# A change to a kernel

A Trainium2 kernel in raw Bass. Each change is traced through the code before it is run; then its result is given, and at the end why.

## The inputs

From the reference program:

~~~python
kernel_name = 'mk_recurrent_d2_jaxref_r8_695a0a'
~~~

The reference program's inputs, by name, type and shape:

~~~text
L0_attn_x: float32 [8, 512, 128]
L0_attn_Wq: float32 [128, 128]
L0_attn_Wk: float32 [128, 128]
L0_attn_Wv: float32 [128, 128]
L0_attn_Wo: float32 [128, 128]
L0_attn_bo: float32 [128]
L0_attn_gamma: float32 [128]
L0_attn_beta: float32 [128]
L0_ffn_router_w: float32 [8, 128]
L0_ffn_w1: float32 [8, 512, 128]
L0_ffn_b1: float32 [8, 512]
L0_ffn_w2: float32 [8, 128, 512]
L0_ffn_b2: float32 [8, 128]
L1_attn_Wqkv: float32 [384, 128]
L1_attn_bqkv: float32 [384]
L1_attn_Wd: float32 [128, 128]
L1_attn_bd: float32 [128]
L1_ffn_w_g: float32 [128, 8]
L1_ffn_c_fc: float32 [8, 128, 512]
L1_ffn_c_proj: float32 [8, 512, 128]
~~~

## The kernel

This version passes the check below. Parts that the changes do not touch are left out, as marked.

~~~python
from contextlib import ExitStack
from itertools import count
import concourse.bass as bass
import numpy as np
from concourse import mybir
P = 128
B, L, D = 8, 512, 128
T = B * L
NT = T // P
LT = L // P
E, H = 8, 512
HC = H // P
NH = 16
# ... lines 14 to 22 stand in the diff
ROWS = len(K_PARTS) * HD
EPS = 1e-5
BIG = -2.0 ** 100
F32 = mybir.dt.float32
BF16 = mybir.dt.bfloat16
# ... lines 28 to 30 left out
AX_X = mybir.AxisListType.X
STAGES = count()
class Chain:
    def __init__(self, eng, sem):
        self.eng, self.sem, self.n = eng, sem, 0
    def __call__(self, ins):
        self.n += 1
        ins.then_inc(self.sem, 1)
        self.eng.wait_ge(self.sem, self.n)
def tensors(nc, ctx):
    sems, stage = [], next(STAGES)
    def sb(name, shape, dt=F32):
        return ctx.enter_context(nc.sbuf_tensor(name, shape, dt))
    def sem(name):
        sems.append(nc.alloc_semaphore(f"{name}_{stage}"))
        return sems[-1]
# ... lines 47 to 52 left out
def normalise(nc, name, x_dram, x, xn, xnT, ident, bank):
    G = LT
    with ExitStack() as ctx:
        sb, sem = tensors(nc, ctx)
# ... lines 57 to 60 left out
        dve_done, xn_ready = sem(name + "dve_done"), sem(name + "xn_ready")
        turned, copied = sem(name + "turned"), sem(name + "copied")
        var_ready, std_ready = sem(name + "var_ready"), sem(name + "std_ready")
        block = ctx.enter_context(nc.Block())
        @block.sync
        def _(sp):
            if x_dram is not None:
                for g in range(B):
                    sp.dma_start(x[:, g * G:(g + 1) * G, :],
                                 x_dram[g].rearrange("(t p) d -> p t d", p=P)).then_inc(x_in[g], 16)
        @block.vector
        def _(dve):
            link = Chain(dve, dve_done)
            for g in range(B):
                s = slice(g * G, (g + 1) * G)
# ... lines 76 to 83 left out
                nc.vector.tensor_scalar(rstd[:, s], mv[:, s, 1], EPS, None, ALU.add).then_inc(var_ready, 1)
            for g in range(B):
                dve.wait_ge(std_ready, g + 1)
                s = slice(g * G, (g + 1) * G)
                link(nc.vector.reciprocal(rstd[:, s], rstd[:, s]))
                for t in range(g * G, (g + 1) * G):
                    last = nc.vector.tensor_scalar(xn[:, t, :], x[:, t, :], mv[:, t, 0:1], rstd[:, t:t + 1],
                                                   ALU.subtract, ALU.mult)
                last.then_inc(xn_ready, 1)
        @block.tensor
        def _(pe):
            for g in range(B):
                pe.wait_ge(xn_ready, g + 1)
                if g >= 2:
                    pe.wait_ge(copied, g - 1)
                for t in range(G):
                    last = nc.tensor.transpose(bank[g % 2][:, t * P:(t + 1) * P], xn[:, g * G + t, :], ident[:, :])
                last.then_inc(turned, 1)
        @block.scalar
        def _(act):
            for g in range(B):
                act.wait_ge(var_ready, g + 1)
                nc.scalar.activation(rstd[:, g * G:(g + 1) * G], rstd[:, g * G:(g + 1) * G], ACT.Sqrt).then_inc(std_ready, 1)
            for g in range(B):
                act.wait_ge(turned, g + 1)
                nc.scalar.copy(xnT[:, g * L:(g + 1) * L], bank[g % 2][:, :]).then_inc(copied, 1)
def linear_attention(nc, xn, xnT, s, w, ident, bank):
    with ExitStack() as ctx:
        sb, sem = tensors(nc, ctx)
        wk, wqv, wo = sb("wk", [P, D]), sb("wqv", [P, 2, D]), sb("wo", [P, D])
        rows = sb("rows", [P, 3, D])
# ... lines 115 to 127 left out
        out_mm, out_read, dve_done = sem("out_mm"), sem("out_read"), sem("attn_dve_done")
        block = ctx.enter_context(nc.Block())
        ps_k, ps_qv, ps_kT, ps_qT, ps_c, ps_o = bank[0], (bank[1], bank[2]), bank[3], bank[4], bank[5], bank[6]
        @block.sync
        def _(sp):
            for dst, src in ((wk[:, :], w["Wk"]), (wqv[:, 0, :], w["Wq"]), (wqv[:, 1, :], w["Wv"]), (wo[:, :], w["Wo"])):
                sp.dma_start(dst, src).then_inc(w_in, 16)
            for i, n in enumerate(("bo", "gamma", "beta")):
                sp.dma_start(rows[:, i, :], w[n].rearrange("(a d) -> a d", a=1).broadcast_to([P, D])).then_inc(w_in, 16)
# ... lines 137 to 185 left out
        def _(act):
            for b in range(B):
# ... lines 188 to 191 left out
                nc.scalar.activation(ek[:, :], ps_k[:, :], ACT.Exp, bias=neg_kmax[:, 0:1],
                                     accum_out=ksum[:, 0:1]).then_inc(k_exp, 1)
# ... lines 194 to 211 left out
                nc.scalar.copy(eqT[:, :], ps_qT[:, :]).then_inc(q_copied, 1)
# ... lines 213 to 215 left out
        def _(dve):
            link = Chain(dve, dve_done)
            def row(i):
                return rows[:, i:i + 1, :].broadcast_to([P, LT, D])
            def maxima(b):
                dve.wait_ge(k_mm, b + 1)
                nc.vector.tensor_reduce(neg_kmax[:, :], ps_k[:, :], AX_X, ALU.max, negate=True).then_inc(k_max, 1)
# ... lines 223 to 230 left out
            for b in range(B):
# ... lines 232 to 247 left out
                nc.vector.tensor_scalar(cw[:, :], ps_c[:, P:2 * P], rk[:, 0:1], float(D) ** -0.5, ALU.mult,
                                        ALU.mult).then_inc(cw_copied, 1)
# ... lines 250 to 264 left out
            nc.vector.tensor_scalar(rstd[:, :], mv[:, :, 1], EPS, None, ALU.add).then_inc(var_ready, 1)
# ... lines 266 to 275 left out
def gate(nc, name, xnT, wg_dram, capacity, cwT_dram, const, bank):
    with ExitStack() as ctx:
        sb, sem = tensors(nc, ctx)
# ... lines 279 to 290 left out
        before = sb(name + "before", [P, 2, E, NT])
        w_in, logits_mm, oh_ready = sem(name + "w_in"), sem(name + "logits_mm"), sem(name + "oh_ready")
        gap_ready, gap_exp, dve_done = sem(name + "gap_ready"), sem(name + "gap_exp"), sem(name + "dve_done")
        ranks_mm, cw_ready, cw_turned = sem(name + "ranks_mm"), sem(name + "cw_ready"), sem(name + "cw_turned")
        cw_copied, cw_out = sem(name + "cw_copied"), sem(name + "cw_out")
        block = ctx.enter_context(nc.Block())
        iota8, ones, upper, ident = const["iota8"], const["ones"], const["upper"], const["ident"]
        @block.sync
        def _(sp):
            sp.dma_start(wg[:, :], wg_dram).then_inc(w_in, 16)
            sp.wait_ge(cw_copied, 1)
            for h in range(2):
                sp.dma_start(cwT_dram.rearrange("(h e) (t p) -> h (e t) p", h=2, p=P)[h],
                             cwT[:, h, :]).then_inc(cw_out, 16)
            sp.wait_ge(cw_out, 32)
# ... lines 306 to 323 left out
        def _(act):
            act.wait_ge(gap_ready, 1)
            nc.scalar.activation(gap[:, :], gap[:, :], ACT.Exp).then_inc(gap_exp, 1)
        @block.vector
        def _(dve):
# ... lines 329 to 365 left out
            nc.vector.tensor_tensor(cw[:, :, :], cw[:, :, :], cw2[:, :, :], ALU.add).then_inc(cw_ready, 1)
            dve.wait_ge(cw_turned, 1)
            nc.vector.tensor_copy(cwT[:, :, :].rearrange("p h q -> p (h q)"), bank[3][:, 0:2 * P]).then_inc(cw_copied, 1)
def experts(nc, name, xnT, acc, w1_dram, w2_dram, b1_dram, b2_dram, cwT_dram, bank):
    NC = T // L
    with ExitStack() as ctx:
        sb, sem = tensors(nc, ctx)
# ... lines 373 to 379 left out
        term = sb(name + "term", [P, 2, L])
        w_in = [sem(f"{name}w_in{i}") for i in range(2)]
        b2_in, up_mm, gelu_done = sem(name + "b2_in"), sem(name + "up_mm"), sem(name + "gelu_done")
        down_mm, term_done, acc_done = sem(name + "down_mm"), sem(name + "term_done"), sem(name + "acc_done")
        bias_mm, acc_set = sem(name + "bias_mm"), sem(name + "acc_set")
        block = ctx.enter_context(nc.Block())
# ... lines 386 to 389 left out
        def _(sp):
            def load(pair, i):
# ... lines 392 to 396 left out
                sp.dma_start(cwb[i][:, :], cwT_dram[bass.ds(e, 1), :].broadcast_to([P, T])).then_inc(w_in[i], 16)
# ... lines 398 to 402 left out
            with sp.Fori(1, E // 2) as pair:
                for i in range(2):
                    sp.wait_ge(down_mm, (pair * 2 + i - 1) * NC)
                    sp.wait_ge(term_done, (pair * 2 + i - 1) * NC)
                    load(pair, i)
        @block.tensor
        def _(pe):
            def up(pair, i, c, first):
                k = (pair * 2 + i) * NC + c
                if c == 0:
                    landed(pe, i, pair)
                for hc in range(HC):
                    if not first:
                        pe.wait_ge(gelu_done, k * HC + (hc + 1 - HC))
                    nc.tensor.matmul(bank[hc][:, :], w1[i][:, hc * P:(hc + 1) * P], xnT[:, c * L:(c + 1) * L],
                                     start=True, stop=True).then_inc(up_mm, 1)
            def down(pair, i, c, first):
                k = (pair * 2 + i) * NC + c
                pe.wait_ge(gelu_done, k * HC + HC)
                if not first:
                    pe.wait_ge(term_done, k - 1)
                for hc in range(HC):
                    last = nc.tensor.matmul(bank[4 + c % 2][:, :], w2[i][:, hc, :], h[c % 2][:, hc, :],
                                            start=(hc == 0), stop=(hc == HC - 1))
                last.then_inc(down_mm, 1)
            def step(pair, i, c, peeled):
# ... lines 429 to 449 left out
            down(E // 2 - 1, 1, NC - 1, False)
        @block.scalar
        def _(act):
            def step(pair, i, c, first):
                k = (pair * 2 + i) * NC + c
                if c == 0 and b1_dram is not None:
                    landed(act, i, pair)
                if not first:
# ... lines 458 to 462 left out
            for i in range(2):
                for c in range(NC):
                    step(0, i, c, i == 0 and c < 2)
            with act.Fori(1, E // 2) as pair:
                for i in range(2):
                    for c in range(NC):
                        step(pair, i, c, False)
        @block.vector
        def _(dve):
            def weigh(pair, i, c, first):
                k = (pair * 2 + i) * NC + c
                if c == 0:
                    landed(dve, i, pair)
                if not first:
                    dve.wait_ge(acc_done, k - 1)
                dve.wait_ge(down_mm, k + 1)
                nc.vector.tensor_tensor(term[:, c % 2, :], bank[4 + c % 2][:, :], cwb[i][:, c * L:(c + 1) * L],
                                        ALU.mult).then_inc(term_done, 1)
            def add(pair, i, c):
                k = (pair * 2 + i) * NC + c
                dve.wait_ge(term_done, k + 1)
                nc.vector.tensor_tensor(acc[:, c * L:(c + 1) * L], acc[:, c * L:(c + 1) * L], term[:, c % 2, :],
                                        ALU.add).then_inc(acc_done, 1)
            def step(pair, i, c, peeled):
                weigh(pair, i, c, peeled and i == 0 and c < 2)
                if c:
                    add(pair, i, c - 1)
                elif i:
                    add(pair, 0, NC - 1)
                elif not peeled:
                    add(pair - 1, 1, NC - 1)
            if b2_dram is None:
                nc.vector.memset(acc[:, :], 0.0).then_inc(acc_set, NC)
            for c in range(NC if b2_dram is not None else 0):
                dve.wait_ge(bias_mm, c + 1)
                nc.vector.tensor_copy(acc[:, c * L:(c + 1) * L], bank[6 + c % 2][:, :]).then_inc(acc_set, 1)
            dve.wait_ge(acc_set, NC)
            for i in range(2):
                for c in range(NC):
                    step(0, i, c, True)
            with dve.Fori(1, E // 2) as pair:
                for i in range(2):
                    for c in range(NC):
                        step(pair, i, c, False)
            add(E // 2 - 1, 1, NC - 1)
class ExpertSteps:
    NC = T // L
    def __init__(self, nc, sb, sem, xnT, acc, w1_dram, w2_dram, cwT_dram, hidden, up_banks, down_bank):
# ... lines 511 to 516 left out
        self.term = sb("step_term", [P, 2, L])
# ... lines 518 to 520 left out
        self.term_done, self.acc_done = sem("step_term"), sem("step_acc")
    def load_expert(self, sp, e):
        if e >= 2:
            sp.wait_ge(self.down_mm, (e - 1) * self.NC)
        sp.dma_start(self.w1[e % 2][:, :], self.w1_dram[e]).then_inc(self.w_in[e % 2], 16)
        sp.dma_start(self.w2[e % 2][:, :, :], self.w2_dram[e].rearrange("(c p) d -> p c d", p=P)).then_inc(self.w_in[e % 2], 16)
    def load_weights(self, sp, k):
        e, c = divmod(k, self.NC)
        if k >= 2:
            sp.wait_ge(self.term_done, k - 1)
        sp.dma_start(self.cwb[k % 2][:, :], self.cwT_dram[e:e + 1, c * L:(c + 1) * L].broadcast_to([P, L])).then_inc(self.cw_in[k % 2], 16)
    def up(self, pe, k):
        e, c = divmod(k, self.NC)
        pe.wait_ge(self.w_in[e % 2], 32 * (e // 2 + 1))
        for hc in range(HC):
            if k >= 1:
                pe.wait_ge(self.gelu_done, (k - 1) * HC + hc + 1)
            self.nc.tensor.matmul(self.up_banks[hc][:, :], self.w1[e % 2][:, hc * P:(hc + 1) * P],
                                  self.xnT[:, c * L:(c + 1) * L], start=True, stop=True).then_inc(self.up_mm, 1)
    def down(self, pe, k):
        e = k // self.NC
        pe.wait_ge(self.gelu_done, (k + 1) * HC)
        if k >= 1:
            pe.wait_ge(self.term_done, k)
        for hc in range(HC):
            last = self.nc.tensor.matmul(self.down_bank[:, :], self.w2[e % 2][:, hc, :], self.h[k % 2][:, hc, :],
                                         start=(hc == 0), stop=(hc == HC - 1))
        last.then_inc(self.down_mm, 1)
    def gelu(self, act, k):
        if k >= 2:
            act.wait_ge(self.down_mm, k - 1)
        for hc in range(HC):
            act.wait_ge(self.up_mm, k * HC + hc + 1)
            self.nc.scalar.activation(self.h[k % 2][:, hc, :], self.up_banks[hc][:, :], ACT.Gelu).then_inc(self.gelu_done, 1)
    def weigh(self, dve, k):
        c = k % self.NC
        dve.wait_ge(self.cw_in[k % 2], 16 * (k // 2 + 1))
        if k >= self.NC + 2:
            dve.wait_ge(self.acc_done, k - self.NC - 1)
# ... lines 560 to 574 stand in the diff
        g = sb(name + "g", [P, 2, LT, P])
        turned, silu_done, prod_done, done = sem(name + "turned"), sem(name + "silu"), sem(name + "prod"), sem(name + "done")
        stored = sem(name + "stored")
        block = ctx.enter_context(nc.Block())
        @block.tensor
        def _(pe):
            for b in range(B):
                if b >= 2:
                    pe.wait_ge(silu_done, b - 1)
                for t in range(LT):
                    last = nc.tensor.transpose(bank[b % 2][:, t * P:(t + 1) * P],
                                               acc[:, (b * LT + t) * P:(b * LT + t + 1) * P], ident[:, :])
                last.then_inc(turned, 1)
        @block.scalar
        def _(act):
            for b in range(B):
                act.wait_ge(turned, b + 1)
                if b >= 2:
                    act.wait_ge(done, b - 1)
                nc.scalar.activation(g[:, b % 2, :, :].rearrange("p t d -> p (t d)"), bank[b % 2][:, :],
                                     ACT.Silu).then_inc(silu_done, 1)
        @block.vector
        def _(dve):
            for b in range(B):
                ts = slice(b * LT, (b + 1) * LT)
                dve.wait_ge(silu_done, b + 1)
                nc.vector.tensor_tensor(g[:, b % 2, :, :], g[:, b % 2, :, :], s[:, ts, :], ALU.mult).then_inc(prod_done, 1)
                dve.wait_ge(prod_done, b + 1)
                nc.vector.tensor_tensor(out[:, ts, :], g[:, b % 2, :, :], x[:, ts, :], ALU.add).then_inc(done, 1)
        @block.sync
        def _(sp):
            if out_dram is not None:
                for b in range(B):
                    sp.wait_ge(done, b + 1)
                    sp.dma_start(out_dram[b].rearrange("(t p) d -> p t d", p=P),
                                 out[:, b * LT:(b + 1) * LT, :]).then_inc(stored, 16)
                sp.wait_ge(stored, 16 * B)
def project_qkv(nc, xnT, w, k_stack, q_stack, vT_dram, v_heads):
    bank = w["bank"]
    with ExitStack() as ctx:
        sb, sem = tensors(nc, ctx)
# ... lines 616 to 618 left out
        part = sb("rot_part", [P, 2, L])
# ... lines 620 to 627 left out
        block = ctx.enter_context(nc.Block())
        PER_ROW = 16 * 4 * len(K_PARTS)
        @block.sync
        def _(sp):
# ... lines 632 to 635 left out
            for b in range(B):
                sp.wait_ge(v_done, b + 1)
                sp.dma_start(vT_dram[:, b * L:(b + 1) * L], v[:, b % 2, :]).then_inc(v_out[b % 2], 16)
                for i, (stack, parts) in enumerate(((q_stack, Q_PARTS), (k_stack, K_PARTS))):
                    sp.wait_ge(split_done, 2 * b + i + 1)
                    for term, p in enumerate(parts):
                        for hh in range(2):
                            sp.dma_start(stack[b, hh, term * HD:(term + 1) * HD].rearrange("d s t -> (d s) t"),
# ... lines 644 to 646 left out
            for b in range(B):
                sp.dma_start(v_heads[b * NH:(b + 1) * NH, :, :],
                             vT_dram.rearrange("(h d) (b t) -> b h d t", h=NH, b=B)[b]).then_inc(v_in, 16)
# ... lines 650 to 653 left out
        def _(pe):
            pe.wait_ge(w_in, 64)
            for b in range(B):
                rhs = xnT[:, b * L:(b + 1) * L]
                if b >= 1:
                    pe.wait_ge(rotated, 2 * b)
                    pe.wait_ge(v_done, b)
                for i in range(5):
                    lhsT = wT[:, i * D:(i + 1) * D] if i < 3 else wsT[:, (i - 3) * D:(i - 2) * D]
                    nc.tensor.matmul(bank[i][:, :], lhsT, rhs, start=True, stop=True).then_inc(mm, 1)
        @block.scalar
        def _(act):
            act.wait_ge(w_in, 64)
            for b in range(B):
# ... lines 668 to 673 left out
                for i in range(2):
                    act.wait_ge(rotated, 2 * b + i + 1)
                    nc.scalar.copy(split[:, i, b % 2, 0, :], qk[:, i, b % 2, :]).then_inc(hi_done, 1)
                for i in range(2):
                    act.wait_ge(rest_done, 2 * b + i + 1)
                    nc.scalar.copy(split[:, i, b % 2, 1, :], rest[:, i, b % 2, :]).then_inc(mid_done, 1)
        @block.vector
        def _(dve):
            dve.wait_ge(w_in, 64)
            for b in range(B):
                dve.wait_ge(mm, 5 * b + 5)
                for i in range(2):
                    d = qk[:, i, b % 2, :]
                    nc.vector.scalar_tensor_tensor(out=d, in0=bank[i][:, :], scalar=bias[:, i:i + 1], in1=rot[:, 0, :],
                                                   op0=ALU.add, op1=ALU.mult)
                    if b or i:
                        dve.wait_ge(rotated, 2 * b + i)
                    nc.vector.scalar_tensor_tensor(out=part[:, i, :], in0=bank[3 + i][:, :], scalar=bias[:, 3 + i:4 + i],
                                                   in1=rot[:, 1, :], op0=ALU.add, op1=ALU.mult).then_inc(part_done, 1)
                    dve.wait_ge(part_done, 2 * b + i + 1)
                    nc.vector.tensor_tensor(d, d, part[:, i, :], ALU.add).then_inc(rotated, 1)
# ... lines 695 to 699 left out
                    dve.wait_ge(mid_done, 2 * b + i + 1)
                    nc.vector.tensor_tensor(split[:, i, b % 2, 2, :], rest[:, i, b % 2, :], split[:, i, b % 2, 1, :],
                                            ALU.subtract).then_inc(split_done, 1)
def solve_attention(nc, A, xnT, acc, w, k_stack, q_stack, max_dram, sum_dram, a_dram):
    bank, big, ident = w["bank"], w["big"], w["ident"]
# ... lines 705 to 716 stand in the diff
        Eoff = shared[:, 0:4 * 3 * 2 * P].rearrange("p (n j h q) -> p n j h q", n=4, j=3, h=2)
        RT = shared[:, 4 * 3 * 2 * P:].rearrange("p (b u q) -> p b u q", b=2, u=LT)
        hidden = [shared[:, i * HC * L:(i + 1) * HC * L].rearrange("p (c t) -> p c t", c=HC) for i in range(2)]
# ... lines 720 to 727 stand in the diff
        masks = sb("masks", [P, 2, P], BF16)
        identb = sb("identb", [P, P], BF16)
        one = sb("one", [P, 32])
        c_in, set_done = sem("solve_c_in"), sem("set_done")
        steps = ExpertSteps(nc, sb, sem, xnT, acc, w["L1_ffn_c_fc"], w["L1_ffn_c_proj"], w["cwT_dram"], hidden,
                            bank[3:7], bank[7])
        with nc.Block() as block:
            @block.sync
            def _(sp):
                sp.dma_start(Rb[:, 0:2, :], w["masks"]).then_inc(c_in, 16)
                for i in range(2):
                    steps.load_expert(sp, i)
                    steps.load_weights(sp, i)
            @block.vector
            def _(dve):
                nc.vector.tensor_copy(identb[:, :], ident[:, :])
                for i in range(2):
                    nc.vector.memset(Qexp[i][:, :, :], 0.0)
                dve.wait_ge(c_in, 16)
# ... lines 747 to 753 stand in the diff
                nc.gpsimd.memset(one[:, HD:HD + 1], 1.0).then_inc(set_done, 1)
                pool.wait_ge(set_done, 1)
        for I in range(-1, LT):
# ... lines 757 to 764 stand in the diff
            def _(sp):
                sp.dma_start(a_dram, A[:, :, :]).then_inc(a_out, 16)
                sp.wait_ge(a_out, 16)
def attend(nc, I, Kst, Qmax, Qexp, k_stack, q_stack, max_dram, sum_dram, mx, mxp, mxT, masks, identb, Ed, Eoff, Apos, one, RT, Rb,
           bank, big):
    now, ahead = I >= 0, I + 1 < LT
    scale = float(HD) ** -0.5
    n_loads = 2 * (1 + 2 * now + ahead)
    keys_now, keys_ahead = (I + 1) * P, (I + 2) * P
    keys = keys_ahead if ahead else keys_now
    with ExitStack() as ctx:
        sb, sem = tensors(nc, ctx)
# ... lines 777 to 783 stand in the diff
        def _(pool):
            for i in range(2):
                if i:
                    pool.wait_ge(ones_set, 2)
                for hh in range(2):
                    nc.gpsimd.memset(Kst[i][64 * hh + 32:64 * hh + 64, :, :], 1.0).then_inc(ones_set, 1)
        @block.sync
        def _(sp):
# ... lines 792 to 794 left out
            def regroup(b):
                sp.wait_ge(sum_out[b % 2], 16 * (b // 2 + 1))
                for u in range(LT):
                    sp.dma_start(Rb[b * NH + 4 * u:b * NH + 4 * u + 4, :, :],
                                 sum_dram[b][:, u, :].rearrange("(g r) q -> g r q", g=4)[:, 0:HD + 1, :]).then_inc(sum_in, 16)
            for b in range(B):
# ... lines 801 to 808 stand in the diff
                    if ahead:
                        sp.wait_ge(max_mm, NH * (b - 1))
                for hh in range(2):
                    r = slice(64 * hh, 64 * hh + ROWS)
                    sp.dma_start(Kst[i][r, :, 0:keys], k_stack[b, hh, :, :, 0:keys]).then_inc(loaded[i], 16)
                    if ahead:
                        sp.dma_start(Qmax[i][r, hh::2, :], q_stack[b, hh, :, :, keys_now:keys_ahead]).then_inc(loaded[i], 16)
                    if now:
                        sp.dma_start(Qexp[i][r, hh::2, :], q_stack[b, hh, :, :, I * P:keys_now]).then_inc(loaded[i], 16)
# ... lines 818 to 823 left out
            if now:
# ... lines 825 to 827 left out
                sp.wait_ge(sum_in, 64 * B)
            if ahead:
                sp.wait_ge(max_copied, 1)
                for b in range(B):
                    for hh in range(2):
                        sp.dma_start(max_dram[b, hh], mxT[b * NH + hh * NSLOT:b * NH + (hh + 1) * NSLOT, :, :]).then_inc(max_out, 16)
                sp.wait_ge(max_out, 16 * 2 * B)
        @block.tensor
        def _(pe):
            def exp_logits(b, s):
                n = b * NSLOT + s
                if n >= 2:
                    pe.wait_ge(exp_done, n - 1)
                for J in range(I + 1):
                    out = big[n % 2][:, J * 2 * P:(J + 1) * 2 * P]
                    last = nc.tensor.matmul(out, Kst[b % 2][:, s, J * P:(J + 1) * P], Qexp[b % 2][:, 2 * s:2 * s + 2, :],
                                            start=True, stop=(J < I), skip_group_check=True)
                last = nc.tensor.matmul(out, identb[:, :], masks[:, 1:2, :].broadcast_to([P, 2, P]), start=False,
                                        stop=True, skip_group_check=True)
                last.then_inc(exp_mm, 1)
            def max_logits(b, s):
                for j in range(2):
                    m = (b * NSLOT + s) * 2 + j
                    if m >= 2:
                        pe.wait_ge(max_done, m - 1)
                    nc.tensor.matmul(bank[4 + m % 2][:, 0:keys_ahead], Qmax[b % 2][:, 2 * s + j, :],
# ... lines 854 to 856 left out
            def sums(b, u):
                n = b * NSLOT + 2 * u
# ... lines 859 to 861 left out
                for J in range(I, -1, -1):
                    for g in range(4):
                        bh = b * NH + 4 * u + g
                        row = (J * BH + bh) * (HD + 1)
                        last = nc.tensor.matmul(bank[6 + b % 2][32 * g:32 * g + 32, u * P:(u + 1) * P],
                                                one[:, :] if J == I else Apos[:, row:row + 32],
                                                Ed[:, bh, :] if J == I else Eoff[:, (n + g // 2) % 4, J, g % 2, :],
                                                start=(J == I), stop=(J == 0), skip_group_check=True)
                last.then_inc(sum_mm, 1)
            for b in range(B):
                pe.wait_ge(loaded[b % 2], 16 * n_loads * (b // 2 + 1))
                for s in range(NSLOT):
# ... lines 874 to 881 left out
            if ahead:
                pe.wait_ge(parts_done, 5)
                pe.wait_ge(max_done, BH)
# ... lines 885 to 888 left out
        def _(act):
            for n in range(B * NSLOT if now else 0):
                b, s = divmod(n, NSLOT)
                act.wait_ge(exp_mm, n + 1)
                if I:
                    if n >= 4:
                        act.wait_ge(sum_mm, n // 2 - 1)
                    nc.scalar.activation(Eoff[:, n % 4, 0:I, :, :].rearrange("p j h q -> p (j h q)"),
                                         big[n % 2][:, 0:I * 2 * P], ACT.Exp, scale=scale)
                nc.scalar.activation(Ed[:, 2 * n:2 * n + 2, :].rearrange("p h q -> p (h q)"),
# ... lines 899 to 905 stand in the diff
                        m = b * NH + h
                        dve.wait_ge(max_mm, m + 1)
                        c = b * NH + (h % 2) * NSLOT + h // 2
                        nc.vector.tensor_reduce(mx[:, 0, c:c + 1], bank[4 + m % 2][:, 0:keys_ahead], AX_X, ALU.max,
                                                negate=True).then_inc(max_done, 1)
# ... lines 911 to 916 left out
            if ahead:
                link = Chain(dve, parts_done)
                dve.wait_ge(max_done, BH)
                link(nc.vector.tensor_copy(mxp[:, 0, :], mx[:, 0, :]))
                link(nc.vector.tensor_tensor(mx[:, 1, :], mx[:, 0, :], mxp[:, 0, :], ALU.subtract))
                link(nc.vector.tensor_copy(mxp[:, 1, :], mx[:, 1, :]))
                link(nc.vector.tensor_tensor(mx[:, 0, :], mx[:, 1, :], mxp[:, 1, :], ALU.subtract))
                link(nc.vector.tensor_copy(mxp[:, 2, :], mx[:, 0, :]))
# ... lines 925 to 1042 stand in the diff
        sb, sem = tensors(nc, ctx)
        wdT, bd, aT = sb("wdT", [P, D]), sb("bd", [P, D]), sb("aT", [P, T])
        x_in = sem("x_in")
        w_in, a_in, mm, read = sem("wd_in"), [sem(f"a_in{b}") for b in range(B)], sem("wd_mm"), sem("wd_read")
        block = ctx.enter_context(nc.Block())
        @block.sync
        def _(sp):
            sp.dma_start(wdT[:, :], w["wdT"]).then_inc(w_in, 16)
            sp.dma_start(bd[:, :], w["bd"].rearrange("(a d) -> a d", a=1).broadcast_to([P, D])).then_inc(w_in, 16)
            for b in range(B):
                sp.dma_start(aT[:, b * L:(b + 1) * L],
                             a_dram.rearrange("(b h) d t -> b (h d) t", b=B)[b]).then_inc(a_in[b], 16)
            sp.dma_start(x[:, :, :].rearrange("p (b t) d -> p b t d", b=B),
                         x_dram.rearrange("b (t p) d -> p b t d", p=P)).then_inc(x_in, 16)
            sp.wait_ge(x_in, 16)
        @block.tensor
        def _(pe):
            pe.wait_ge(w_in, 32)
            for b in range(B):
                pe.wait_ge(a_in[b], 16)
                if b >= 2:
                    pe.wait_ge(read, b - 1)
                for t in range(LT):
                    last = nc.tensor.matmul(bank[b % 2][:, t * P:(t + 1) * P], aT[:, (b * LT + t) * P:(b * LT + t + 1) * P],
                                            wdT[:, :], start=True, stop=True)
                last.then_inc(mm, 1)
        @block.vector
        def _(dve):
            dve.wait_ge(w_in, 32)
            for b in range(B):
                dve.wait_ge(mm, b + 1)
                nc.vector.tensor_tensor(s[:, b * LT:(b + 1) * LT, :], bank[b % 2][:, :].rearrange("p (t d) -> p t d", t=LT),
                                        bd[:, :].rearrange("p (a d) -> p a d", a=1).broadcast_to([P, LT, D]),
                                        ALU.add).then_inc(read, 1)
def program(nc, w, cst, out, dbg=None):
    with ExitStack() as ctx:
        sb, sem = tensors(nc, ctx)
        big = [ctx.enter_context(nc.psum_tensor(f"banks{i}", [P, 1024], F32)) for i in range(4)]
        bank = [big[i // 2][:, (i % 2) * 512:(i % 2 + 1) * 512] for i in range(8)]
        cwT_dram = nc.dram_tensor("cwT_dram", (E, T), F32).ap()
        const = {n: sb(n + "_c", list(cst[n].shape)) for n in ("ident", "upper", "ones", "iota8")}
# ... lines 1084 to 1086 left out
            def _(sp):
                for n, t in const.items():
                    sp.dma_start(t[:, :], cst[n]).then_inc(c_in, 16)
                sp.wait_ge(c_in, 16 * len(const))
        ident = const["ident"]
# ... lines 1092 to 1094 left out
        a_dram = nc.dram_tensor("a_dram", (BH, HD, L), F32).ap()
        k_stack = nc.dram_tensor("k_stack", (B, 2, ROWS, NSLOT, L), BF16).ap()
        q_stack = nc.dram_tensor("q_stack", (B, 2, ROWS, NSLOT, L), BF16).ap()
        max_dram = nc.dram_tensor("max_dram", (B, 2, NSLOT, 3, P), BF16).ap()
        sum_dram = nc.dram_tensor("sum_dram", (B, P, LT, P), F32).ap()
        more = {**w, **cst, "bank": bank, "big": big, "ident": ident, "cwT_dram": cwT_dram}
        with ExitStack() as layer:
            sb, _ = tensors(nc, layer)
            x, xn, s = sb("x", [P, NT, D]), sb("xn", [P, NT, D]), sb("s", [P, NT, D])
            normalise(nc, "n0_", w["L0_attn_x"], x, xn, xnT, ident, bank)
            linear_attention(nc, xn, xnT, s, {n: w["L0_attn_" + n] for n in ("Wq", "Wk", "Wv", "Wo", "bo", "gamma", "beta")},
                             ident, bank)
# ... lines 1107 to 1109 left out
            combine(nc, "c0_", x, s, acc, x, x_dram, ident, bank)
            normalise(nc, "n1_", None, x, xn, xnT, ident, bank)
        gate(nc, "g1_", xnT, w["L1_ffn_w_g"], CAP, cwT_dram, const, bank)
        acc = ctx.enter_context(nc.sbuf_tensor("acc1", [P, T], F32))
        with ExitStack() as layer:
            sb, _ = tensors(nc, layer)
            A = sb("A", [P, HD, L])
            project_qkv(nc, xnT, more, k_stack, q_stack, vT_dram, A)
            solve_attention(nc, A, xnT, acc, more, k_stack, q_stack, max_dram, sum_dram, a_dram)
        with ExitStack() as layer:
# ... lines 1120 to 1122 left out
            combine(nc, "c1_", x, s, acc, x, out, ident, bank)
def _layouts(a):
# ... lines 1125 to 1129 left out
    w["L0_b1T"] = a["L0_ffn_b1"].reshape(E, HC, P).transpose(0, 2, 1)
    for n in ("L1_ffn_w_g", "L1_ffn_c_fc", "L1_ffn_c_proj"):
        w[n] = a[n]
    order = np.arange(D).reshape(NSLOT, 2, HD).transpose(1, 2, 0)
    swap = order[:, [1, 0, *range(2, HD)]].ravel()
# ... lines 1135 to 1143 left out
def _constants():
    i = np.arange(P)
    t = np.arange(L, dtype=np.float32)
    rot = np.zeros((2, HD, NSLOT, 2, L), np.float32)
# ... lines 1148 to 1177 left out
~~~

## The check

Each version is built for the chip and then run in the instruction-level simulator with its race detector on. The run must end, and the outputs must be finite and agree with the reference within bounds. A version can fail by a data race, a semaphore race, a deadlock, NaN or inf, wrong values, a read of memory that it has not written, or a refusal by the build. The simulator fills memory that was never written with NaN and refuses most reads of bytes that still belong to an earlier tile.

## Change 1, to the kernel above

~~~diff
--- before.py
+++ after.py
@@ -14,9 +14,12 @@
 HD = D // NH
 BH = B * NH
 CAP = 1280
-SB = 64
-NSUB = P // SB
-STEP_US = 7.0
+GROUP = 4
+OWN = 8
+PRODS = 4
+RING = 32
+STEP_US = 9.0
+AHEAD = 16
 NSLOT = NH // 2
 K_PARTS = (0, 1, 2, 0, 1, 0)
 Q_PARTS = (0, 0, 0, 1, 1, 2)
@@ -560,15 +563,15 @@
         dve.wait_ge(self.down_mm, k + 1)
         out = self.acc[:, c * L:(c + 1) * L] if k < self.NC else self.term[:, k % 2, :]
         self.nc.vector.tensor_tensor(out, self.down_bank[:, :], self.cwb[k % 2][:, :], ALU.mult).then_inc(self.term_done, 1)
-    def add(self, dve, k):
+    def add(self, pool, k):
         if k < self.NC:
             return
         c = k % self.NC
-        dve.wait_ge(self.term_done, k + 1)
-        if k >= 2 * self.NC:
-            dve.wait_ge(self.acc_done, k - 2 * self.NC + 1)
+        pool.wait_ge(self.term_done, k + 1)
+        if k > self.NC:
+            pool.wait_ge(self.acc_done, k - self.NC)
         out = self.acc[:, c * L:(c + 1) * L]
-        self.nc.vector.tensor_tensor(out, out, self.term[:, k % 2, :], ALU.add).then_inc(self.acc_done, 1)
+        self.nc.gpsimd.tensor_tensor(out, out, self.term[:, k % 2, :], ALU.add).then_inc(self.acc_done, 1)
 def combine(nc, name, x, s, acc, out, out_dram, ident, bank):
     with ExitStack() as ctx:
         sb, sem = tensors(nc, ctx)
@@ -705,12 +708,11 @@
     with ExitStack() as ctx:
         sb, sem = tensors(nc, ctx)
         probs = sb("Kst_Pn", [P, NSLOT * L])
+        assert RING * P == NSLOT * L
         Kst = [probs[:, i * NSLOT * L // 2:(i + 1) * NSLOT * L // 2].bitcast(BF16).rearrange("p (s t) -> p s t", s=NSLOT)
                for i in range(2)]
-        Pn = probs[:, 0:SB * SB].rearrange("p (i j) -> p i j", i=SB)
-        second = sb("Qmax1_upd", [P, NH * P // 2])
-        Qmax = [sb("Qmax0", [P, NH, P], BF16), second[:, :].bitcast(BF16).rearrange("p (h q) -> p h q", h=NH)]
-        upd = second[0:SB, 0:BH * HD].rearrange("p (b d) -> p b d", d=HD)
+        Pn = probs[:, :].rearrange("p (i j) -> p i j", i=RING)
+        Qmax = [sb(f"Qmax{i}", [P, NH, P], BF16) for i in range(2)]
         Qexp = [sb(f"Qexp{i}", [P, NH, P], BF16) for i in range(2)]
         Ed = sb("Ed", [P, BH, P])
         shared = sb("Eoff_RT_hidden", [P, 4 * 2 * L])
@@ -720,8 +722,7 @@
         Apos = sb("Apos", [P, (LT * BH) * (HD + 1) + 32])
         Rb = sb("Rb", [P, HD + 1, P])
         rZ = sb("rZ", [P, P])
-        pd = sb("pd", [P, SB])
-        prod = sb("prod", [P, HD, SB])
+        prod = sb("prod", [P, PRODS, P])
         mx = sb("mx", [P, 2, BH])
         mxp = sb("mxp", [P, 3, BH], BF16)
         mxT = sb("mxT", [P, 3, P], BF16)
@@ -747,7 +748,8 @@
                 nc.vector.tensor_copy(masks[:, :, :], Rb[:, 0:2, :])
             @block.gpsimd
             def _(pool):
-                nc.gpsimd.memset(Qmax[0][:, :, :], 0.0)
+                for i in range(2):
+                    nc.gpsimd.memset(Qmax[i][:, :, :], 0.0)
                 nc.gpsimd.memset(Apos[:, :], 1.0)
                 nc.gpsimd.memset(one[:, 0:HD], 0.0)
                 nc.gpsimd.memset(one[:, HD + 1:32], 0.0)
@@ -757,8 +759,7 @@
             attend(nc, I, Kst, Qmax, Qexp, k_stack, q_stack, max_dram, sum_dram, mx, mxp, mxT, masks, identb, Ed, Eoff, Apos,
                    one, RT, Rb, bank, big)
             if I >= 0:
-                for s in range(NSUB):
-                    solve_block(nc, I, s, Ed, upd, Rb, rZ, Pn, pd, prod, A, Apos, ident, bank, steps)
+                solve_block(nc, I, Ed, Rb, rZ, Pn, prod, A, Apos, ident, bank, steps)
         a_out = sem("a_out")
         with nc.Block() as block:
             @block.sync
@@ -777,7 +778,7 @@
         loaded = [sem(f"stacks_in{i}") for i in range(2)]
         max_mm, max_done, exp_mm, exp_done = sem("max_mm"), sem("max_done"), sem("exp_mm"), sem("exp_done")
         sum_mm, sum_read, sum_out = sem("sum_mm"), sem("sum_read"), [sem(f"sum_out{i}") for i in range(2)]
-        sum_in, ones_set, zeros_set = sem("sum_in"), sem("ones_set"), sem("zeros_set")
+        sum_in, ones_set = sem("sum_in"), sem("ones_set")
         parts_done, max_turned, max_copied, max_out = sem("parts"), sem("max_turned"), sem("max_copied"), sem("max_out")
         block = ctx.enter_context(nc.Block())
         @block.gpsimd
@@ -801,8 +802,6 @@
                 i = b % 2
                 if b < 2:
                     sp.wait_ge(ones_set, 2 + 2 * b)
-                if b == 1:
-                    sp.wait_ge(zeros_set, 1)
                 if b >= 2:
                     if now:
                         sp.wait_ge(exp_mm, NSLOT * (b - 1))
@@ -899,7 +898,6 @@
                                      big[n % 2][:, I * 2 * P:(I + 1) * 2 * P], ACT.Exp, scale=scale).then_inc(exp_done, 1)
         @block.vector
         def _(dve):
-            nc.vector.memset(Qmax[1][:, :, :], 0.0).then_inc(zeros_set, 1)
             for b in range(B):
                 if ahead:
                     for h in range(NH):
@@ -925,118 +923,120 @@
                 dve.wait_ge(max_turned, 1)
                 nc.vector.tensor_copy(mxT[:, :, :].rearrange("p a q -> p (a q)"),
                                       bank[4][:, :].bitcast(BF16)[:, 0:3 * P]).then_inc(max_copied, 1)
-def solve_block(nc, I, s, Ed, upd, Rb, rZ, Pn, pd, prod, A, Apos, ident, bank, steps):
+def row_us(r):
+    return 0.55 + 0.0083 * (r + 1)
+def solve_block(nc, I, Ed, Rb, rZ, Pn, prod, A, Apos, ident, bank, steps):
+    per = steps.NC * E // LT
+    k0 = I * per
+    turned_by = [min(P, AHEAD + next((r for r in range(0, P, GROUP) if sum(map(row_us, range(r))) > STEP_US * (k + 1)), P))
+                 for k in range(per)] + [P]
+    turned_by = [range(a // GROUP, b // GROUP) for a, b in zip([0] + turned_by, turned_by)]
     with ExitStack() as ctx:
         sb, sem = tensors(nc, ctx)
-        upd_mm, upd_copied, upd_turned = sem("upd_mm"), sem("upd_copied"), sem("upd_turned")
-        probs_turned, probs_read, dve_done = sem("probs_turned"), sem("probs_read"), sem("solve_dve")
-        rz_done, solved, rows_turned, rows_copied = sem("rz_done"), sem("solved"), sem("rows_turned"), sem("rows_copied")
+        rz_done, rb_done = sem("rz_done"), sem("rb_done")
+        probs_turned, probs_in = sem("probs_turned"), sem("probs_in")
+        own_done, row_done, rows_turned, rows_copied = sem("own_done"), sem("row_done"), sem("rows_turned"), sem("rows_copied")
         block = ctx.enter_context(nc.Block())
-        r0, t0 = s * SB, I * P + s * SB
-        per = steps.NC * E // (LT * NSUB)
-        k0 = (I * NSUB + s) * per
-        first_down = k0 - (s > 0)
-        downs = range(first_down, k0 + per - (s < NSUB - 1))
-        PER = 512 // SB
-        NG = SB // PER
+        t0 = I * P
         solved_rows = Apos[:, I * BH * (HD + 1):(I + 1) * BH * (HD + 1)].rearrange("p (b d) -> p b d", d=HD + 1)
         @block.sync
         def _(sp):
-            if s == 0 and I:
+            if I:
                 for i in range(2):
                     steps.load_expert(sp, 2 * I + i)
             for k in range(max(k0, 2), k0 + per):
                 steps.load_weights(sp, k)
         @block.tensor
         def _(pe):
-            steps.up(pe, k0)
-            if s:
-                for bh in range(BH):
-                    row = (I * BH + bh) * (HD + 1)
-                    last = nc.tensor.matmul(bank[bh // 64][0:SB, (bh % 64) * HD:(bh % 64 + 1) * HD],
-                                            Ed[0:r0, bh, r0:r0 + SB], Apos[0:r0, row:row + HD], start=True, stop=True)
-                last.then_inc(upd_mm, 1)
-                pe.wait_ge(upd_copied, 1)
-                for d in range(HD):
-                    last = nc.tensor.transpose(bank[2][:, d * SB:(d + 1) * SB], upd[:, :, d], ident[0:SB, 0:SB])
-                last.then_inc(upd_turned, 1)
-            for n in range(NG):
-                if n >= 2:
-                    pe.wait_ge(probs_read, n - 1)
-                for i in range(PER):
-                    last = nc.tensor.transpose(bank[n % 2][:, i * SB:(i + 1) * SB],
-                                               Ed[r0:r0 + SB, :, r0 + n * PER + i], ident[r0:r0 + SB, r0:r0 + SB])
+            def turn(g):
+                if g >= 2:
+                    pe.wait_ge(probs_in, (g - 1) * GROUP)
+                keys = -(-(g + 1) * GROUP // 32) * 32
+                for i in range(GROUP):
+                    last = nc.tensor.transpose(bank[g % 2][:, i * P:i * P + keys], Ed[0:keys, :, g * GROUP + i],
+                                               ident[0:keys, 0:keys])
                 last.then_inc(probs_turned, 1)
-            for k in range(k0, k0 + per):
-                if k > k0:
-                    steps.up(pe, k)
-                if k - 1 in downs:
-                    steps.down(pe, k - 1)
-            if s == NSUB - 1:
-                steps.down(pe, k0 + per - 1)
-            pe.wait_ge(solved, 1)
+            for k in range(per):
+                for g in turned_by[k]:
+                    turn(g)
+                steps.up(pe, k0 + k)
+                if k:
+                    steps.down(pe, k0 + k - 1)
+            for g in turned_by[per]:
+                turn(g)
+            steps.down(pe, k0 + per - 1)
+            pe.wait_ge(probs_in, P)
             for d in range(HD):
-                last = nc.tensor.transpose(bank[d // 4][0:r0 + SB, (d % 4) * P:(d % 4 + 1) * P],
-                                           A[:, d, I * P:t0 + SB], ident[:, :])
-            last.then_inc(rows_turned, 1)
+                pe.wait_ge(row_done, HD * (P - 2) + d + 1)
+                last = nc.tensor.transpose(bank[d // 4][:, (d % 4) * P:(d % 4 + 1) * P], A[:, d, t0:t0 + P], ident[:, :])
+                if d % 4 == 3:
+                    last.then_inc(rows_turned, 1)
         @block.scalar
         def _(act):
-            steps.gelu(act, k0)
-            if s:
-                act.wait_ge(upd_mm, 1)
-                for i in range(2):
-                    last = nc.scalar.copy(upd[:, 64 * i:64 * i + 64, :], bank[i][0:SB, :].rearrange("p (b d) -> p b d", d=HD))
-                last.then_inc(upd_copied, 1)
-            for k in range(k0 + 1, k0 + per):
-                steps.gelu(act, k)
-            act.wait_ge(rows_turned, 1)
+            def copy(g):
+                act.wait_ge(probs_turned, g + 1)
+                if (g + 1) * GROUP > RING:
+                    act.wait_ge(row_done, HD * ((g + 1) * GROUP - RING - 1))
+                for i in range(GROUP):
+                    r = g * GROUP + i
+                    nc.scalar.activation(Pn[:, r % RING, 0:r + 1], bank[g % 2][:, i * P:i * P + r + 1], ACT.Copy,
+                                         scale=rZ[:, r:r + 1]).then_inc(probs_in, 1)
+            act.wait_ge(rz_done, 1)
+            for k in range(per):
+                for g in turned_by[k]:
+                    copy(g)
+                steps.gelu(act, k0 + k)
+            for g in turned_by[per]:
+                copy(g)
             for i in range(2):
-                last = nc.scalar.copy(solved_rows[0:r0 + SB, :, 4 * i:4 * i + 4].rearrange("p b d -> p d b"),
-                                      bank[i][0:r0 + SB, :].rearrange("p (d b) -> p d b", d=4))
-            last.then_inc(rows_copied, 1)
+                act.wait_ge(rows_turned, i + 1)
+                nc.scalar.copy(solved_rows[:, :, 4 * i:4 * i + 4].rearrange("p b d -> p d b"),
+                               bank[i][:, :].rearrange("p (d b) -> p d b", d=4)).then_inc(rows_copied, 1)
+        @block.gpsimd
+        def _(pool):
+            for k in range(k0, k0 + per):
+                steps.add(pool, k)
         @block.vector
         def _(dve):
-            link = Chain(dve, dve_done)
-            rows = A[:, :, t0:t0 + SB]
-            if s == 0:
-                link(nc.vector.reciprocal(rZ[:, :], Rb[:, HD, :]))
-                link(nc.vector.tensor_tensor(Rb[:, 0:HD, :], Rb[:, 0:HD, :],
-                                             rZ[:, :].rearrange("p (a q) -> p a q", a=1).broadcast_to([P, HD, P]), ALU.mult))
-            else:
-                dve.wait_ge(upd_turned, 1)
-                link(nc.vector.tensor_tensor(prod[:, :, :], bank[2][:, 0:HD * SB].rearrange("p (d q) -> p d q", d=HD),
-                                             rZ[:, r0:r0 + SB].rearrange("p (a q) -> p a q", a=1).broadcast_to([P, HD, SB]), ALU.mult))
-                link(nc.vector.tensor_tensor(Rb[:, 0:HD, r0:r0 + SB], Rb[:, 0:HD, r0:r0 + SB], prod[:, :, :], ALU.add))
-            for n in range(NG):
-                dve.wait_ge(probs_turned, n + 1)
-                z = rZ[:, r0 + n * PER:r0 + (n + 1) * PER].rearrange("p (i a) -> p i a", a=1).broadcast_to([P, PER, SB])
-                nc.vector.tensor_tensor(Pn[:, n * PER:(n + 1) * PER, :],
-                                        bank[n % 2][:, :].rearrange("p (i j) -> p i j", i=PER), z,
-                                        ALU.mult).then_inc(probs_read, 1)
-            dve.wait_ge(probs_read, NG)
-            diag = Pn.rearrange("p i j -> p (i j)")[:, ::SB + 1]
-            link(nc.vector.tensor_copy(pd[:, :], diag))
-            link(nc.vector.tensor_tensor(rows, rows, pd[:, :].rearrange("p (a q) -> p a q", a=1).broadcast_to([P, HD, SB]), ALU.mult))
-            nc.vector.memset(diag, 1.0)
-            link(nc.vector.tensor_tensor(rows, rows, Rb[:, 0:HD, r0:r0 + SB], ALU.add))
+            def own_terms(g, part):
+                ts = slice(t0 + g * OWN, t0 + (g + 1) * OWN)
+                first = g * OWN % RING
+                diag = Pn.rearrange("p i j -> p (i j)")[:, first * P + g * OWN:(first + OWN - 1) * P + (g + 1) * OWN:P + 1]
+                if part == 0:
+                    dve.wait_ge(probs_in, (g + 1) * OWN)
+                    nc.vector.tensor_tensor(A[:, :, ts], A[:, :, ts], diag.rearrange("p (a i) -> p a i", a=1).broadcast_to([P, HD, OWN]),
+                                            ALU.mult).then_inc(own_done, 1)
+                else:
+                    dve.wait_ge(own_done, 3 * g + 1)
+                    nc.vector.memset(diag, 1.0).then_inc(own_done, 1)
+                    nc.vector.tensor_tensor(A[:, :, ts], A[:, :, ts], Rb[:, 0:HD, g * OWN:(g + 1) * OWN],
+                                            ALU.add).then_inc(own_done, 1)
+            nc.vector.reciprocal(rZ[:, :], Rb[:, HD, :]).then_inc(rz_done, 1)
+            dve.wait_ge(rz_done, 1)
+            nc.vector.tensor_tensor(Rb[:, 0:HD, :], Rb[:, 0:HD, :], rZ[:, :].rearrange("p (a q) -> p a q", a=1).broadcast_to([P, HD, P]),
+                                    ALU.mult).then_inc(rb_done, 1)
+            dve.wait_ge(rb_done, 1)
+            own_terms(0, 0)
+            own_terms(0, 1)
             step, us = 0, 0.0
-            for r in range(1, SB):
-                n = r + 1
-                link(nc.vector.tensor_tensor(prod[:, :, 0:n], A[:, :, t0:t0 + n],
-                                             Pn[:, r:r + 1, 0:n].broadcast_to([P, HD, n]), ALU.mult))
-                last = nc.vector.tensor_reduce(A[:, :, t0 + r], prod[:, :, 0:n], AX_X, ALU.add)
-                if r < SB - 1:
-                    link(last)
-                else:
-                    last.then_inc(solved, 1)
-                us += 0.35 + 0.017 * r
-                if step < len(downs) and us > STEP_US * (step + 1):
-                    steps.weigh(dve, downs[step])
-                    steps.add(dve, downs[step])
-                    step, us = step + 1, us + 1.2
-            for k in downs[step:]:
-                steps.weigh(dve, k)
-                steps.add(dve, k)
+            for r in range(1, P):
+                g = r // OWN + 1
+                if r % OWN in (OWN - 4, OWN - 2) and g < P // OWN:
+                    own_terms(g, (r % OWN) // (OWN - 2))
+                if r % OWN == 0 or r == 1:
+                    dve.wait_ge(own_done, 3 * (r // OWN + 1))
+                for d in range(HD):
+                    if r > 1 or d >= PRODS:
+                        dve.wait_ge(row_done, HD * (r - 1) + d + 1 - PRODS)
+                    nc.vector.scalar_tensor_tensor(out=prod[:, d % PRODS, 0:r + 1], in0=A[:, d, t0:t0 + r + 1], scalar=1.0,
+                                                   in1=Pn[:, r % RING, 0:r + 1], op0=ALU.mult, op1=ALU.mult,
+                                                   accum_out=A[:, d, t0 + r:t0 + r + 1]).then_inc(row_done, 1)
+                us += row_us(r)
+                if step < per and us > STEP_US * (step + 1) + STEP_US:
+                    steps.weigh(dve, k0 + step)
+                    step += 1
+            for k in range(step, per):
+                steps.weigh(dve, k0 + k)
 def project_out(nc, x, x_dram, s, w, a_dram):
     bank = w["bank"]
     with ExitStack() as ctx:
~~~

### Trace

1. The hunks in order.
 - Constants: SB, NSUB, STEP_US go; GROUP=4, OWN=8, PRODS=4, RING=32, STEP_US=9.0, AHEAD=16 arrive.
 - `ExpertSteps.add`: VectorE to GpSimd, over `acc`, `term`, `term_done`, `acc_done`.
 - `solve_attention`: `Pn` is all of `probs` as [32,128]; `Qmax1` is its own tensor; `upd` and `pd` go; `prod` is [4,128]; Pool zeroes both Qmax.
 - `attend`: the DVE memset of Qmax[1] and `zeros_set` go.
 - `solve_block`: one call per I, with new semaphores `rb_done`, `probs_in`, `own_done`, `row_done`; banks 0 and 1; a Pool stream.

2. Space. Qmax1 was 1024 fp32 = 4096 B and is 16·128·2 = 4096 B. `prod` was 8·64·4 = 2048 B and is 4·128·4 = 2048 B. `pd` saves 256 B. `Pn`: 32·128 = 4096 = 8·512 elements, so the assert holds. Nothing grows.

3. Removed `zeros_set`. Is Qmax[1] zero before its loads? The setup block memsets both Qmax on Pool ahead of the `one` memset whose `set_done` Pool waits on, and `attend` comes in later blocks. The old memset had to repeat because `upd` overwrote that memory; `upd` is gone and the loads always write the same rows and heads. Kst is clobbered by `Pn`, but `attend` sets its pad rows and loads the rest anew each time, and `Pn` covered 64·64 = 4096 elements before too.

4. `add` on Pool. NC = 8, per = 64/4 = 16. Add k is increment number k−7 of `acc_done`. Add 8 waits `term_done` 9 only. Add 9 waits `acc_done` 1, add 16 waits 8, so acc chunk 0 written by add 8 has landed. Chunks written by weigh k<8 are covered, since `term_done` k+1 counts all earlier weighs. Does weigh overwrite a live term slot? Weigh 10 waits `acc_done` ≥ 1, which is add 8, the previous reader of slot 0. Weigh 63 waits 54, which is add 61. Both operands are fp32 in SBUF, legal on GpSimd, and Pool's own waits cover its consecutive instructions.

5. PE turns. g=0: keys = 32; g=8: −(−36//32)·32 = 64; g=31: 128. Input `Ed[0:keys, :, col]` is [keys,128] and output is [128,keys] in a 512-column bank; ACT reads only 0:r+1 ≤ 4(g+1) ≤ keys. Bank reuse: turn(2) waits `probs_in` 4, all of group 0; turn(31) waits 120, groups 0 to 29. No collision. Expert work holds banks 3 to 7.

6. ACT copies. `scale=rZ[:, r:r+1]` is a per-partition pointer, read after `rz_done` 1. Ring: group 8 writes slots 0–3 and waits `row_done` 8·3 = 24, the end of row 3. Row r's increments end at 8r, so rows 1–3 make 24. Group 31 waits 8·95 = 760, and slot 31 last held row 95. Row 0 has no row instruction; its diagonal memset finished before row 1, which waits `own_done` 3. The ring is safe.

7. `own_terms`. g=0: part 0 waits `probs_in` 8 and makes `own_done` 1; part 1 waits 1, then the memset and add make 3. Row 4 runs part 0 of g=1 (waits 16), row 6 part 1 (6//6=1, waits 4), and row 8 waits 6. Last: rows 116 and 118 handle g=15 and row 120 waits 48. The diagonal for g=4 starts at 0·128+32, step 129, ends before 7·128+40: eight elements, right columns. The columns touched lie beyond the current row, so they are disjoint from the row reads. `Rb` is read after `rb_done` 1.

8. Row instructions. Does row r read A[d, r−1] after it landed? That is increment 8(r−2)+d+1; the wait is 8(r−1)+d−3, four larger. Row 2, d=0: waits 5, needs 1. Row 127, d=7: waits 1012, needs 1008. The `prod` slot: the instruction four earlier is increment 8(r−1)+d−3, exactly the wait. Row 1, d<4 needs only `own_done` 3, and d=4 waits 1. `accum_out` lands on column r, also the last column of in0; the DVE page makes the accumulator read a second instruction after the main one, so the input is consumed first. Each d touches only its own strip.

9. The arithmetic: column r starts as V·P_rr + R·rZ; with diagonal 1.0 the sum gives that plus Σ_{j<r} P_rj·A_j, the same recurrence that the sub-blocks solved. Row 0 needs no sum. `Rb[:, HD]` is read by the reciprocal and the in-place multiply covers 0:HD only.

10. Deadlock. Row sums: Σ over 0..r−1 first exceeds 9 at r=16 (9.93), so 32 rows precede up(k0); for 18 at r=28 (18.8), so 44 rows precede the next up. PE's down(k−1) waits weigh(k−2), which DVE issues once us > 9k. The rows turned by then reach r_k+16, with r_k set by 9(k+1), while DVE at row r needs at most r+12. Conversely weigh(k−1), at us > 9(k+1), needs down(k−1), behind copies that need rows up to about r_k−17; DVE has passed r_k−5 or so by then. Both directions have slack. Is ACT's order compatible? It is copies then gelu per k, as on PE. At the tail, total us is about 139, so the weighs up to step 13 fall inside the loop; the last two follow it. All 128 rows are turned by k=14 or earlier, and down(15) waits only weigh 14.

11. Tail. PE waits `probs_in` 128, then `row_done` 1008+d+1, the exact increment of row 127, d. `rows_turned` after d=3 frees ACT to read bank 0 while PE writes bank 1: different banks. SP loads experts 2I and 2I+1, whose waits 16I−8+… up to 16I on `down_mm` are already met, since the prior blocks did 16I downs. `hidden` shares memory with `Eoff`, but down(k0+15) lies in the same block, so nothing spans into `attend`.

12. The riskiest access is the reuse of Pn slots by ACT under DVE reads, closed by `act.wait_ge(row_done, HD * ((g + 1) * GROUP - RING - 1))`; next is the row recurrence, closed by its `row_done` wait. Residual doubt rests on the overlapping accumulator output and on that instruction's summing rule, for which the Trainium skill does not say more. No fault was met; a pass is expected.

Verdict before the run: it passes the check (chance of passing: 83 in 100).

### Result

The version passed the check.

## Why change 1 passed

A near version deadlocked:

~~~text
DeadlockException: Deadlock detected!
simulate(): machine quiescent with 46 timeline(s) still parked — deadlock:
  core 0 I-6267: parked on SemWait { wait: SyncWait { sync_type: semaphore, id: 110, ant_name: Some("step_term_11"), wait_mode: sem_ge_imm, wait_value: Some(11), wait_reg: None }, receive_overhead_ns: 0 }
  core 0 I-6599: parked on SemWait { wait: SyncWait { sync_type: semaphore, id: 110, ant_name: Some("step_term_11"), wait_mode: sem_ge_imm, wait_value: Some(11), wait_reg: None }, receive_overhead_ns: 29 }
[cut]
~~~

From that version to this one:

~~~diff
--- before.py
+++ after.py
@@ -20,5 +20,5 @@
 RING = 32
 STEP_US = 9.0
-AHEAD_US = 10.0
+AHEAD = 16
 NSLOT = NH // 2
 K_PARTS = (0, 1, 2, 0, 1, 0)
@@ -929,5 +929,5 @@
     per = steps.NC * E // LT
     k0 = I * per
-    turned_by = [next((r for r in range(0, P, GROUP) if sum(map(row_us, range(r))) > STEP_US * k + AHEAD_US), P)
+    turned_by = [min(P, AHEAD + next((r for r in range(0, P, GROUP) if sum(map(row_us, range(r))) > STEP_US * (k + 1)), P))
                  for k in range(per)] + [P]
     turned_by = [range(a // GROUP, b // GROUP) for a, b in zip([0] + turned_by, turned_by)]
~~~

The place most likely to break is the static interleaving of PE transposes and DVE rows. PE runs `turned_by[k]`, then `up`, then `down` of step k−1, which waits for weigh k−2. DVE issues that weigh once `us` passes 9k, but its rows need transposed probabilities first: `dve.wait_ge(probs_in, (g + 1) * OWN)` at row r asks for at most r+12 rows.

The near version shows the failure. A wait on `step_term_11` for 11 needs the eleventh weigh, weigh 10; from the code, down 11, add 10 and load 12 all wait for it, and likely the printed pair is among them. Weigh 10 follows row 108 (`us` first above 108 there). Row 108 first runs `own_terms` for g=14, needing `probs_in` 120. With `STEP_US * k + AHEAD_US` at k=12 the threshold is 118, first passed at r=116. Only 116 rows are turned before `down` 11, so PE waits for DVE and DVE for PE.

The passing formula, `min(P, AHEAD + ...)`, gives 116+16, capped to 128. In general its r lies beyond the weigh's row, so 16 more rows cover the 12 needed. The rule comes from the code's waits and in-order issue. The opposite limit, the 32-slot ring, is slack: the copies need rows only to r−17.

The trace in hindsight. Step 10 decided it: the need of r+12 against r_k+16 is the margin that the near version lacked. One detail there is false: "down(15) waits only weigh 14"; it also waits `gelu_done` 64, and the conclusion stands. Step 12 ranks Pn slot reuse as riskiest, although the near run failed on the order that step 10 had closed. Step 8's "so the input is consumed first" rests on an inference about the overlapping accumulator output. The pass shows that the simulator accepts that operand overlap and its values; it settles nothing about the chip.

To carry over. When a change hard-codes how far one engine's queue runs ahead of another by estimated times, compare in rows what the consumer's furthest wait needs before each awaited step with what the producer has issued by then, near the late, costly rows too.
